# A change to a kernel

A Trainium2 kernel in Tile for eight cores. Each change is traced through the code before it is run; then its result is given, and at the end why.

## The reference

~~~python
import numpy as np
import jax
import jax.numpy as jnp
def _softmax(x, axis=-1):
    return jax.nn.softmax(x, axis=axis)
def _gelu(x):
    return jax.nn.gelu(x, approximate=True)
def _silu(x):
    return jax.nn.silu(x)
def _sigmoid(x):
    return jax.nn.sigmoid(x)
def _layernorm(x, axis=-1, eps=1e-05):
    m = jnp.mean(x, axis=axis, keepdims=True)
    v = jnp.var(x, axis=axis, keepdims=True)
    return (x - m) / jnp.sqrt(v + eps)
def _scatter_add(tgt, idx, src, axis=0):
    return tgt.at[idx].add(src)
def _segment_sum(src, seg, n):
    return jax.ops.segment_sum(src, seg, n)
kernel_name = 'mk_xattn_ffn_d1_seqx_r8_fc8fdf'
def setup_float32(seed: int=0):
    np.random.seed(seed)
    _w = jnp.asarray
    def _rec_inputs():
        import jax
        import jax.numpy as jnp
        _rk = jax.random.key(0)
        x = 7.22e-05 + 1 * jax.random.normal(jax.random.fold_in(_rk, 1), (16, 64, 256), jnp.float32)
        _lenS = 64 - jax.random.randint(jax.random.fold_in(_rk, 7), (16,), 0, max(1, 64 // 4) + 1, jnp.int32)
        _lenS2 = 64 - jax.random.randint(jax.random.fold_in(_rk, 8), (16,), 0, max(1, 64 // 4) + 1, jnp.int32)
        _ctx_2048P = jax.random.normal(jax.random.fold_in(_rk, 11), (16, 16, 256), jnp.float32)
        _ctx_2048c = jax.random.dirichlet(jax.random.fold_in(_rk, 511), 0.3 * jnp.ones((16,), jnp.float32), (16, 64))
        _ctx_2048t = jnp.einsum('bsk,bkd->bsd', _ctx_2048c, _ctx_2048P)
        _ctx_2048t = _ctx_2048t * jax.lax.rsqrt(jnp.mean(jnp.square(_ctx_2048t)) + 1e-12) * 0.953939
        ctx_2048 = 4.13588e-05 + 0.999923 * (_ctx_2048t + 0.3 * jax.random.normal(jax.random.fold_in(_rk, 611), (16, 64, 256), jnp.float32))
        return (x, ctx_2048)
    x, ctx_2048 = _rec_inputs()
    def _L0_xattn_setup():
        import jax, jax.numpy as jnp
        import numpy as np
        N, E, T, H = (8, 64, 256, 8)
        key = jax.random.key(0)
        ks = jax.random.split(key, 6)
        s = 1.0 / np.sqrt(E)
        return {'mask': jax.random.normal(ks[0], (N, E, T), jnp.float32), 'encodings': jax.random.normal(ks[1], (N, E, T), jnp.float32), 'w_in': jax.random.normal(ks[2], (3 * E, E), jnp.float32) * s, 'b_in': jnp.zeros((3 * E,), jnp.float32), 'w_out': jax.random.normal(ks[3], (E, E), jnp.float32) * s, 'b_out': jnp.zeros((E,), jnp.float32), 'w_ct': jax.random.normal(ks[4], (E, E), jnp.float32) * s, 'b_ct': jnp.zeros((E,), jnp.float32), 'local_size': 64}
    _L0_xattn_all = _L0_xattn_setup()
    _L0_xattn_in = {k: v for k, v in _L0_xattn_all.items() if k in ('w_in', 'b_in', 'w_out', 'b_out', 'w_ct', 'b_ct')}
    del _L0_xattn_all
    def _L0_ffn_setup():
        import jax, jax.numpy as jnp
        import numpy as np
        B, S, DIM = (2, 256, 256)
        INTER = 128
        E = 8
        K = 2
        N_SHARED = 1
        ROUTE_SCALE = 1.0
        key = jax.random.key(0)
        ks = jax.random.split(key, 8)
        s_in = 1.0 / np.sqrt(DIM)
        s_hid = 1.0 / np.sqrt(INTER)
        return {'x': jax.random.normal(ks[0], (B, S, DIM), dtype=jnp.float32), 'gate_w': jax.random.normal(ks[1], (E, DIM), dtype=jnp.float32) * s_in, 'w1': jax.random.normal(ks[2], (E, INTER, DIM), dtype=jnp.float32) * s_in, 'w2': jax.random.normal(ks[3], (E, DIM, INTER), dtype=jnp.float32) * s_hid, 'w3': jax.random.normal(ks[4], (E, INTER, DIM), dtype=jnp.float32) * s_in, 'ws1': jax.random.normal(ks[5], (N_SHARED * INTER, DIM), dtype=jnp.float32) * s_in, 'ws2': jax.random.normal(ks[6], (DIM, N_SHARED * INTER), dtype=jnp.float32) * s_hid, 'ws3': jax.random.normal(ks[7], (N_SHARED * INTER, DIM), dtype=jnp.float32) * s_in}
    _L0_ffn_all = _L0_ffn_setup()
    _L0_ffn_in = {k: v for k, v in _L0_ffn_all.items() if k in ('gate_w', 'w1', 'w2', 'w3', 'ws1', 'ws2', 'ws3')}
    del _L0_ffn_all
    return {'x': x, 'ctx_2048': ctx_2048, 'L0_xattn_w_in': _L0_xattn_in['w_in'], 'L0_xattn_b_in': _L0_xattn_in['b_in'], 'L0_xattn_w_out': _L0_xattn_in['w_out'], 'L0_xattn_b_out': _L0_xattn_in['b_out'], 'L0_xattn_w_ct': _L0_xattn_in['w_ct'], 'L0_xattn_b_ct': _L0_xattn_in['b_ct'], 'L0_ffn_gate_w': _L0_ffn_in['gate_w'], 'L0_ffn_w1': _L0_ffn_in['w1'], 'L0_ffn_w2': _L0_ffn_in['w2'], 'L0_ffn_w3': _L0_ffn_in['w3'], 'L0_ffn_ws1': _L0_ffn_in['ws1'], 'L0_ffn_ws2': _L0_ffn_in['ws2'], 'L0_ffn_ws3': _L0_ffn_in['ws3']}
def reference_float32(x, ctx_2048, L0_xattn_w_in, L0_xattn_b_in, L0_xattn_w_out, L0_xattn_b_out, L0_xattn_w_ct, L0_xattn_b_ct, L0_ffn_gate_w, L0_ffn_w1, L0_ffn_w2, L0_ffn_w3, L0_ffn_ws1, L0_ffn_ws2, L0_ffn_ws3):
    import jax
    import jax.numpy as jnp
    def _L0_xattn_ref(mask, encodings, w_in, b_in, w_out, b_out, w_ct, b_ct, local_size):
        import jax, jax.numpy as jnp
        import numpy as np
        N, E, T, H = (8, 64, 256, 8)
        n, e, t = mask.shape
        d = e // H
        x = jnp.transpose(mask, (0, 2, 1))
        qkv = x @ w_in.T + b_in
        q, k, v = jnp.split(qkv, 3, axis=-1)
        q = q.reshape(n, t, H, d)
        k = k.reshape(n, t, H, d)
        v = v.reshape(n, t, H, d)
        scores = jnp.einsum('bqhd,bkhd->bhqk', q, k) / jnp.sqrt(jnp.asarray(d, q.dtype))
        idx = jnp.arange(t)
        band = jnp.abs(idx[:, None] - idx[None, :]) <= local_size
        neg = jnp.asarray(jnp.finfo(scores.dtype).min, scores.dtype)
        scores = jnp.where(band[None, None], scores, neg)
        attn = jax.nn.softmax(scores, axis=-1)
        o = jnp.einsum('bhqk,bkhd->bqhd', attn, v).reshape(n, t, e)
        o = o @ w_out.T + b_out
        o = jnp.transpose(o, (0, 2, 1))
        y = jax.nn.relu(o) * encodings
        out = jnp.einsum('nit,io->not', y, w_ct) + b_ct[None, :, None]
        return out
    def _L0_ffn_ref(x, gate_w, w1, w2, w3, ws1, ws2, ws3):
        import jax, jax.numpy as jnp
        import numpy as np
        B, S, DIM = (2, 256, 256)
        INTER = 128
        E = 8
        K = 2
        N_SHARED = 1
        ROUTE_SCALE = 1.0
        shape = x.shape
        xf = x.reshape(-1, DIM)
        scores = jax.nn.softmax(xf @ gate_w.T, axis=-1)
        weights, idx = jax.lax.top_k(scores, K)
        weights = weights * ROUTE_SCALE
        h = jnp.einsum('td,eid->eti', xf, w1)
        g = jax.nn.silu(h) * jnp.einsum('td,eid->eti', xf, w3)
        eo = jnp.einsum('eti,edi->etd', g, w2)
        comb = jnp.einsum('tke,tk->te', jax.nn.one_hot(idx, E, dtype=xf.dtype), weights)
        y = jnp.einsum('etd,te->td', eo, comb)
        z = jax.nn.silu(xf @ ws1.T) * (xf @ ws3.T) @ ws2.T
        return (y + z).reshape(shape)
    x = x + _L0_xattn_ref(_layernorm(x, axis=-1), ctx_2048, L0_xattn_w_in, L0_xattn_b_in, L0_xattn_w_out, L0_xattn_b_out, L0_xattn_w_ct, L0_xattn_b_ct, 64)
    x = x + _L0_ffn_ref(_layernorm(x, axis=-1), L0_ffn_gate_w, L0_ffn_w1, L0_ffn_w2, L0_ffn_w3, L0_ffn_ws1, L0_ffn_ws2, L0_ffn_ws3)
    return x
_drawn_inputs = setup_float32
def setup_float32(seed=0):
    import zlib
    import numpy as np
    out = dict(_drawn_inputs(seed))
    spreads = {'L0_xattn_b_in': (0.0, 0.1), 'L0_xattn_b_out': (0.0, 0.1), 'L0_xattn_b_ct': (0.0, 0.1)}
    factors = {}
    for name, (base, spread) in spreads.items():
        noise = np.random.default_rng([zlib.crc32(name.encode()), seed]).standard_normal(out[name].shape)
        drawn = base * np.exp(spread * noise) if base else spread * noise
        out[name] = jnp.asarray(drawn.astype(out[name].dtype))
    for name, factor in factors.items():
        out[name] = (out[name] * factor).astype(out[name].dtype)
    return out
def setup_inputs():
    return {k: jnp.asarray(v).astype(jnp.bfloat16) for k, v in setup_float32(0).items()}
def reference(**inputs):
    out = reference_float32(**{k: v.astype(jnp.float32) for k, v in inputs.items()})
    return jax.tree.map(lambda v: v.astype(jnp.bfloat16), out)
~~~

## The kernel

This version passes the check below.

~~~python
from concourse import mybir
from concourse.libnrt import PhysicalAddress, get_dma_mask_from_physical, logical_to_physical_core_id
from concourse.masks import make_identity
F32 = mybir.dt.float32
BF16 = mybir.dt.bfloat16
U32 = mybir.dt.uint32
ALU = mybir.AluOpType
ACTF = mybir.ActivationFunctionType
AX = mybir.AxisListType
ET = mybir.EngineType
LIMIT = 64.0 / 8.0**0.5
def input_shard_spec():
    b = (("core_a", "core_b", "hbm"), None, None)
    return {"x": b, "ctx_2048": b}
def kernel(tc, ins, outs):
    nc = tc.nc
    ins = {k: v[tuple(slice(None) for _ in v.shape)] for k, v in ins.items()}
    out = outs[0][:, :, :]
    with (
        tc.sbuf_pool(name="sb", bufs=1) as sb,
        tc.psum_pool(name="ps", bufs=1) as ps,
        tc.manual_schedule(engines={ET.PE, ET.DVE, ET.Activation, ET.Pool, ET.SP}),
    ):
        _body(tc, nc, ins, out, sb, ps)
def _body(tc, nc, ins, out, sb, ps):
    x = ins["x"].rearrange("b e t -> (b e) t")
    ctx = ins["ctx_2048"].rearrange("b e t -> (b e) t")
    w_in, b_in = ins["L0_xattn_w_in"], ins["L0_xattn_b_in"]
    w_out, b_out = ins["L0_xattn_w_out"], ins["L0_xattn_b_out"]
    w_ct, b_ct = ins["L0_xattn_w_ct"], ins["L0_xattn_b_ct"]
    gate_w = ins["L0_ffn_gate_w"]
    w1, w2, w3 = ins["L0_ffn_w1"], ins["L0_ffn_w2"], ins["L0_ffn_w3"]
    ws1, ws2, ws3 = ins["L0_ffn_ws1"], ins["L0_ffn_ws2"], ins["L0_ffn_ws3"]
    V, S, G, T, Y = nc.vector, nc.scalar, nc.gpsimd, nc.tensor, nc.sync
    def st(shape, dt, name):
        return sb.tile(shape, dt, name=name, tag=name)
    def pS(name, dt=F32):
        return ps.tile([128, 2, 512 if dt == F32 else 1024], dt, name=name, tag="S", bufs=3)
    def pO(c, name, dt=F32):
        return ps.tile([128, 512 if dt == F32 else 1024], dt, name=name, tag=f"o{c}", bufs=1)
    x_sb = st([128, 256], BF16, "x_sb")
    wq = st([128, 2, 64], BF16, "wq")
    wv = st([128, 2, 64], BF16, "wv")
    brow = st([128, 2, 2, 64], BF16, "brow")
    bd4s = st([128, 544], BF16, "bd4s")
    bd4 = bd4s[:, 0:512].rearrange("p (j f) -> p j f", j=4)
    def diag(t, u):
        return t[:].rearrange("p (j f) -> p j f", f=136)[:, :, 64 * u : 64 * u + 64].rearrange(
            "p j (h r) -> p j h r", r=32)[:, :, :, 0:8]
    bd = st([128, 5, 128], BF16, "bd")
    bc = st([128, 3, 1], BF16, "bc")
    bv = bc[:, 2, :]
    gw = st([8, 256], BF16, "gw")
    ctx_sb = st([128, 256], BF16, "ctx_sb")
    w1T = st([128, 2, 1152], BF16, "w1T")
    w3T = st([128, 2, 1152], BF16, "w3T")
    w2T = st([128, 1, 2304], BF16, "w2T")
    S.preload_act_table_set("natural_log_exp_and_others")
    Y.dma_start(out=x_sb[:], in_=x)
    Y.dma_start(out=wq[:], in_=w_in[0:128, :].unsqueeze(1).to_broadcast([128, 2, 64]))
    ones = st([128, 256], BF16, "ones")
    V.memset(ones[:], 1.0)
    V.memset(bd4s[:], 0.0)
    V.memset(brow[:], 0.0)
    for d in range(2):
        Y.dma_start(out=bc[64 * d : 64 * d + 64, :, :], in_=b_in.rearrange("(a e o) -> e a o", a=3, o=1))
    ident = st([128, 128], BF16, "ident")
    make_identity(nc, ident[:])
    G.dma_start(out=wv[0:64, :, :], in_=w_in[128:192, :].unsqueeze(1).to_broadcast([64, 2, 64]))
    G.dma_start(out=wv[64:128, :, :], in_=w_out.unsqueeze(1).to_broadcast([64, 2, 64]))
    def brow_dma(a, src):
        Y.dma_start(out=brow[0:1, a, :, :], in_=src.rearrange("(o u e) -> o u e", o=1, u=1).to_broadcast([1, 2, 64]))
    V.memset(bd[:], 0.0)
    eps = st([128, 1], F32, "eps")
    V.memset(eps[:], 1e-5)
    brow_dma(0, b_out)
    Y.dma_start(out=gw[:], in_=gate_w)
    Y.dma_start(out=ctx_sb[:], in_=ctx)
    for d in range(2):
        Y.dma_start(out=bd[64 * d : 64 * d + 64, 4, 64 * d : 64 * d + 64], in_=w_ct)
    brow_dma(1, b_ct)
    Y.dma_start_transpose(out=w1T[:, :, 0:128], in_=ws1)
    Y.dma_start_transpose(out=w3T[:, :, 0:128], in_=ws3)
    Y.dma_start_transpose(out=w1T[:, :, 128:1152], in_=w1.rearrange("e i d -> (e i) d"))
    Y.dma_start_transpose(out=w3T[:, :, 128:1152], in_=w3.rearrange("e i d -> (e i) d"))
    Y.dma_start_transpose(out=w2T[:, :, 0:256], in_=ws2)
    Y.dma_start_transpose(out=w2T[:, :, 256:2304], in_=w2.rearrange("e d i -> (e d) i"))
    mside = st([128, 64], BF16, "mside")
    mmain = st([128, 128], BF16, "mmain")
    vp = st([128, 2, 4, 4, 32], BF16, "vp")
    vs = st([128, 2, 4, 4, 32], BF16, "vs")
    onesp = st([128, 4, 32], BF16, "onesp")
    oness = st([128, 2, 4, 32], BF16, "oness")
    jmask = st([128, 4], F32, "jmask")
    bqm = st([128, 4], F32, "bqm")
    V.tensor_reduce(out=jmask[:], in_=ident[:].rearrange("p (g j d) -> p j g d", g=4, j=4), axis=AX.XY, op=ALU.add)
    G.tensor_tensor(out=bqm[:], in0=jmask[:], in1=bc[:, 0, :].to_broadcast([128, 4]), op=ALU.mult)
    G.affine_select(out=mmain[:], in_=ones[:, 0:128], pattern=[[1, 128]], compare_op=ALU.is_ge,
                    fill=0.0, base=64, channel_multiplier=-1)
    G.affine_select(out=mmain[:], in_=mmain[:], pattern=[[-1, 128]], compare_op=ALU.is_ge,
                    fill=0.0, base=64, channel_multiplier=1)
    G.affine_select(out=mside[0:64, :], in_=ones[0:64, 0:64], pattern=[[1, 64]], compare_op=ALU.is_ge,
                    fill=0.0, base=0, channel_multiplier=-1)
    G.affine_select(out=mside[64:128, :], in_=ones[64:128, 0:64], pattern=[[-1, 64]], compare_op=ALU.is_ge,
                    fill=0.0, base=0, channel_multiplier=1)
    G.memset(vs[:], 0.0)
    every = st([128, 8, 256], BF16, "every")
    G.memset(every[:], 0.0)
    iota8 = st([128, 8], F32, "iota8")
    G.iota(iota8[:], pattern=[[1, 8]], base=0, channel_multiplier=0, allow_small_or_imprecise_dtypes=True)
    V.memset(onesp[:], 0.0)
    V.memset(oness[:], 0.0)
    for j in range(4):
        V.memset(onesp[:, j, 8 * j : 8 * j + 8], 1.0)
    for a in range(2):
        V.tensor_copy(out=oness[64 * a : 64 * a + 64, a], in_=onesp[64 * a : 64 * a + 64])
    stats1 = st([128, 6], F32, "stats1")
    mv1 = st([128, 2], F32, "mv1")
    stats2 = st([128, 2, 6], F32, "stats2")
    mv2 = st([128, 2], F32, "mv2")
    def ln_rstd(mv, n):
        lv = st([128, 1], F32, "lv" + n)
        rstd = st([128, 1], F32, "rstd" + n)
        S.activation(out=lv[:], in_=mv[:, 1:2], func=ACTF.Ln, bias=eps[:])
        S.activation(out=rstd[:], in_=lv[:], func=ACTF.Exp, scale=-0.5)
        return rstd
    def ln_apply(src, dst, mv, rstd):
        V.tensor_scalar(out=dst, in0=src, scalar1=mv[:, 0:1], scalar2=rstd[:], op0=ALU.subtract, op1=ALU.mult)
    dup = lambda t: t[:].rearrange("p a e -> p (a e)")
    warm = pS("warm")
    def dummy(o, k, start=True):
        n = o.shape[-1]
        for _ in range(k):
            T.matmul(o, ones[:, 0:128], ones[:, 0:n], start=start, stop=True, skip_group_check=True)
    tp = pO(1, "tp", BF16)
    dummy(warm[:, 0, 0:256], 10)
    tp2 = pO(0, "tp2", BF16)
    T.transpose(tp[:, 0:128], dup(wq), ident[:])
    dummy(warm[:, 0, 0:256], 4)
    V.bn_stats(out=stats1[:], in_=x_sb[:])
    V.bn_aggr(out=mv1[:], in_=stats1[:])
    tq = tp[:, 0:128].rearrange("p (a e) -> p a e", a=2)
    tq2 = tp2[:, 0:128].rearrange("p (a e) -> p a e", a=2)
    rstd1 = ln_rstd(mv1, "1")
    hb = [slice(0, 64), slice(64, 128)]
    for d in range(2):
        V.tensor_copy(out=bd[hb[d], 0:2, hb[d]], in_=tq[hb[d]])
    xn = st([128, 256], BF16, "xn")
    ln_apply(x_sb[:], xn[:], mv1, rstd1)
    for d in range(2):
        V.tensor_copy(out=diag(bd4s, d)[hb[d]], in_=tq[hb[d], 0, :].rearrange("p (h j d) -> p j h d", h=2, j=4))
    b2 = brow[:].rearrange("p a b e -> p a (b e)")
    kq = pO(1, "kq")
    qo = [pS(f"qx{j}")[:, 0, 0:256] for j in range(3)] + [kq[:, 256:512]]
    T.transpose(tp2[:, 0:128], dup(wv), ident[:])
    for d in range(2):
        S.copy(out=bd[hb[d], 2:4, hb[d]], in_=tq2[hb[d]])
    T.matmul(kq[:, 0:256], bd[:, 1, :], xn[:], start=True, stop=True)
    for j in range(3):
        T.matmul(qo[j], bd4[:, j, :], xn[:], start=True, stop=True)
    V.memset(vp[:], 0.0)
    kT = st([128, 256], BF16, "kT")
    qm = st([128, 4, 256], BF16, "qm")
    gwT = st([128, 2, 2, 8], BF16, "gwT")
    V.tensor_copy(out=kT[:], in_=kq[:, 0:256])
    T.matmul(qo[3], bd4[:, 3, :], xn[:], start=True, stop=True)
    def q_act(j):
        S.activation(out=qm[:, j, :], in_=qo[j], func=ACTF.Identity, bias=bqm[:, j : j + 1])
    def q_dve(j):
        V.tensor_scalar_add(out=qm[:, j, :], in0=qo[j], scalar1=bqm[:, j : j + 1])
    q_act(0)
    q_dve(1)
    q_act(2)
    q_dve(3)
    SC = 1.0 / (8.0 ** 0.5)
    lnD = st([128, 256], F32, "lnD")
    rD = st([128, 256], F32, "rD")
    on = st([128, 256], BF16, "on")
    yT = st([128, 256], BF16, "yT")
    x2 = st([128, 256], F32, "x2")
    nb = st([128, 1], F32, "nb")
    bcol = st([128, 1], F32, "bcol")
    bctx = st([128, 256], BF16, "bctx")
    x2p = {}
    def x2_0(c):
        cs = slice(128 * c, 128 * c + 128)
        T.matmul(x2p[c], b2[:, 1, :], ones[:, 0:128], start=True, stop=False, skip_group_check=True)
        T.matmul(x2p[c], ident[:], x_sb[:, cs], start=False, stop=False, skip_group_check=True)
        T.matmul(x2p[c], bd[:, 4, :], bctx[:, cs], start=False, stop=False, skip_group_check=True)
    def x2_1(c):
        cs = slice(128 * c, 128 * c + 128)
        T.matmul(x2p[c], bd[:, 4, :], yT[:, cs], start=False, stop=True, skip_group_check=True)
    babs = st([128, 1], F32, "babs")
    def attention(n):
        od = {}
        started = set()
        def od_of(c):
            if c not in od:
                od[c] = pO(c, f"od{c}{n}")
            return od[c][:, 0:256].rearrange("p (a q) -> p a q", a=2)
        def pv_mm(c, g, dst, lhs, rhs, qs, last):
            first = (c, g) not in started
            started.add((c, g))
            T.matmul(od_of(c)[32 * g : 32 * g + 32, dst, qs], lhs, rhs, start=first, stop=last, skip_group_check=True)
        def s_mm(out, r, j, ks, qs):
            T.matmul(out, kT[r, ks], qm[r, j, qs], start=True, stop=True)
        def s_main(c, jp):
            ss = [pS(f"s{c}{jp}{pr}{n}") for pr in range(2)]
            cs = slice(128 * c, 128 * c + 128)
            for jj in range(2):
                for g in range(4):
                    s_mm(ss[g // 2][:, g % 2, 128 * jj : 128 * jj + 128], slice(32 * g, 32 * g + 32), 2 * jp + jj, cs, cs)
            return ss
        def s_side():
            ss = [pS(f"ss{pr}{n}") for pr in range(2)]
            for j in range(4):
                for g in range(4):
                    r = slice(32 * g, 32 * g + 32)
                    o_ = ss[g // 2][:, g % 2, 64 * j : 64 * j + 64]
                    s_mm(o_[0:64], r, j, slice(128, 192), slice(64, 128))
                    s_mm(o_[64:128], r, j, slice(64, 128), slice(128, 192))
            return ss
        def e(ss, mask, w, nm_):
            pms = []
            for pr in range(2):
                src = ss[pr][:, :, 0:256]
                p0 = st([128, 2, 256], BF16, f"p0{nm_}{pr}")
                pm = st([128, 2, 256], BF16, f"pm{nm_}{pr}")
                S.activation(out=p0[:], in_=src, func=ACTF.Exp, scale=SC)
                V.tensor_tensor(out=pm[:].rearrange("p g (j f) -> p (g j) f", f=w),
                                in0=p0[:].rearrange("p g (j f) -> p (g j) f", f=w),
                                in1=mask[:].unsqueeze(1).to_broadcast([128, 512 // w, w]), op=ALU.mult)
                pms.append(pm)
            return pms
        def v_main(pms, c, jp):
            for jj in range(2):
                j = 2 * jp + jj
                for dst in (1, 0):
                    for g in range(4):
                        pv_mm(c, g, dst, vp[:, c, g, j, :] if dst == 0 else onesp[:, j, :],
                              pms[g // 2][:, g % 2, 128 * jj : 128 * jj + 128], slice(0, 128),
                              j == 3 and dst == 0)
        def v_side(pms, a):
                for j in range(4):
                    for dst in (1, 0):
                        for g in range(4):
                            pv_mm(a, g, dst, vs[:, a, g, j, :] if dst == 0 else oness[:, a, j, :],
                                  pms[g // 2][:, g % 2, 64 * j : 64 * j + 64], slice(64 - 64 * a, 128 - 64 * a),
                                  False)
        def norm_a(c):
            cs = slice(128 * c, 128 * c + 128)
            S.activation(out=lnD[:, cs], in_=od_of(c)[:, 1], func=ACTF.Ln)
            S.activation(out=rD[:, cs], in_=lnD[:, cs], func=ACTF.Exp, scale=-1.0)
        def norm_b(c):
            cs = slice(128 * c, 128 * c + 128)
            V.tensor_tensor(out=on[:, cs], in0=od_of(c)[:, 0], in1=rD[:, cs], op=ALU.mult)
        po = {}
        def proj_a(c):
            cs = slice(128 * c, 128 * c + 128)
            T.matmul(po[c][:, 0, 0:128], bd[:, 3, :], on[:, cs], start=True, stop=True)
        def proj_b(c):
            cs = slice(128 * c, 128 * c + 128)
            V.scalar_tensor_tensor(out=yT[:, cs], in0=po[c][:, 0, 0:128], scalar=nb[:], in1=ctx_sb[:, cs],
                                   op0=ALU.max, op1=ALU.mult)
        def proj_c(c):
            V.bn_stats(out=stats2[:, c, :], in_=x2p[c])
            S.copy(out=x2[:, 128 * c : 128 * c + 128], in_=x2p[c])
        qkmax = st([128, 2], F32, "qkmax")
        pv = pO(0, "pv")
        dummy(pv[:, 384:512], 4)
        s0 = s_main(0, 0)
        V.tensor_reduce(out=qkmax[:, 0:1], in_=kT[:], axis=AX.X, op=ALU.max, apply_absolute_value=True)
        for c in range(2):
            cs = slice(128 * c, 128 * c + 128)
            T.matmul(pv[:, cs], xn[:, cs], bd[:, 2, :], start=True, stop=True)
        T.matmul(pv[:, 256:257], bd[:, 3, :], bv, start=True, stop=False)
        T.matmul(pv[:, 256:257], b2[:, 0, :], ones[:, 0:1], start=False, stop=True)
        qu = pO(1, "qu")
        T.matmul(qu[:, 0:256], bd[:, 0, :], xn[:], start=True, stop=True)
        for c in range(2):
            T.matmul(qu[:, 256 + 8 * c : 264 + 8 * c], gw[:, 128 * c : 128 * c + 128], ident[0:8, 0:8],
                     start=True, stop=True)
        vpf = vp[:].rearrange("p c g j f -> p (c g) (j f)")
        vsrc = pv[:, 0:256].rearrange("p (cg j d) -> p cg j d", cg=8, j=4)
        for j in range(4):
            V.tensor_copy(out=vpf[:, :, 40 * j : 40 * j + 8], in_=vsrc[:, :, j, :])
        V.tensor_scalar_mul(out=nb[:], in0=pv[:, 256:257], scalar1=-1.0)
        G.tensor_copy(out=vs[0:64, 0], in_=vp[0:64, 1])
        G.tensor_copy(out=vs[64:128, 1], in_=vp[64:128, 0])
        G.tensor_scalar(out=bcol[:], in0=nb[:], scalar1=-1.0, scalar2=None, op0=ALU.mult)
        G.tensor_scalar(out=bctx[:], in0=ctx_sb[:], scalar1=bcol[:], scalar2=None, op0=ALU.mult)
        s1 = s_side()
        V.tensor_reduce(out=qkmax[:, 1:2], in_=qu[:, 0:256], axis=AX.X, op=ALU.max, apply_absolute_value=True)
        p0 = e(s0, mmain, 128, "a")
        p1 = e(s1, mside, 64, "c")
        s2 = s_main(0, 1)
        od_of(0)
        dummy(od[0][:, 384:512], 10)
        v_main(p0, 0, 0)
        p2 = e(s2, mmain, 128, "b")
        s3 = s_main(1, 0)
        v_side(p1, 0)
        V.tensor_reduce(out=babs[:], in_=bc[:, 0, :], axis=AX.X, op=ALU.max, apply_absolute_value=True)
        gpv = qu[:, 256:272].rearrange("p (c e) -> p c e", c=2)
        V.tensor_copy(out=gwT[:, :, 0, :], in_=gpv)
        V.tensor_scalar_mul(out=gwT[:, :, 1, :], in0=gpv, scalar1=-0.5)
        p3 = e(s3, mmain, 128, "d")
        s4 = s_main(1, 1)
        v_main(p2, 0, 1)
        od_of(1)
        dummy(od[1][:, 384:512], 1)
        v_side(p1, 1)
        for c in range(2):
            po[c] = pS(f"po{c}{n}")
            x2p[c] = po[c][:, 1, 0:128]
            x2_0(c)
        dummy(od[1][:, 384:512], 4, False)
        wm = pS("wm")
        p4 = e(s4, mmain, 128, "e")
        norm_a(0)
        v_main(p3, 1, 0)
        norm_b(0)
        v_main(p4, 1, 1)
        proj_a(0)
        norm_a(1)
        proj_b(0)
        dummy(wm[:, 0, 0:128], 5)
        x2_1(0)
        norm_b(1)
        dummy(wm[:, 0, 0:128], 6)
        proj_a(1)
        proj_b(1)
        proj_c(0)
        dummy(wm[:, 0, 0:128], 6)
        x2_1(1)
        proj_c(1)
        dummy(wm[:, 0, 0:128], 6)
        return qkmax
    qkmax = attention("")
    prod = st([128, 1], F32, "prod")
    pmax = st([1, 1], F32, "pmax")
    flag = st([1, 1], mybir.dt.int32, "flag")
    G.tensor_tensor(out=babs[:], in0=babs[:], in1=qkmax[:, 1:2], op=ALU.add)
    G.tensor_tensor(out=prod[:], in0=qkmax[:, 0:1], in1=babs[:], op=ALU.mult)
    G.tensor_reduce(out=pmax[:], in_=prod[:], axis=AX.C, op=ALU.max)
    G.tensor_scalar(out=flag[:], in0=pmax[:], scalar1=LIMIT, scalar2=None, op0=ALU.is_gt)
    def tail(ds, o):
        S.activation(out=lnD[:], in_=ds[:], func=ACTF.Ln)
        S.activation(out=rD[:], in_=lnD[:], func=ACTF.Exp, scale=-1.0)
        V.tensor_tensor(out=on[:], in0=o, in1=rD[:], op=ALU.mult)
        pt = pS("ptf")
        T.matmul(pt[:, 0, 0:256], bd[:, 3, :], on[:], start=True, stop=True)
        V.scalar_tensor_tensor(out=yT[:], in0=pt[:, 0, 0:256], scalar=nb[:], in1=ctx_sb[:], op0=ALU.max, op1=ALU.mult)
        pt = pS("ptx")
        for c in range(2):
            x2p[c] = pt[:, c, 0:128]
            x2_0(c)
            x2_1(c)
            V.bn_stats(out=stats2[:, c, :], in_=x2p[c])
            S.copy(out=x2[:, 128 * c : 128 * c + 128], in_=x2p[c])
    unsafe = nc.values_load(flag[0:1, 0:1], min_val=0, max_val=1)
    with tc.If(unsafe != 0):
        _row_max_fallback(nc, st, pS, pO, ident, ones, kT, qm, vp, tail)
    xn2 = st([128, 256], BF16, "xn2")
    V.bn_aggr(out=mv2[:], in_=stats2[:])
    rstd2 = ln_rstd(mv2, "2")
    S.preload_act_table_set("silu_and_others")
    wm = pS("wm2")
    xnT = [st([128, 128], BF16, f"xnT{c}") for c in range(2)]
    dummy(wm[:, 0, 0:128], 8)
    xtp = [pO(c, f"xtp{c}", BF16) for c in range(2)]
    for c in range(2):
        cs = slice(128 * c, 128 * c + 128)
        ln_apply(x2[:, cs], xn2[:, cs], mv2, rstd2)
        T.transpose(xtp[c][:, 0:128], xn2[:, cs], ident[:])
    for c in range(2):
        V.tensor_copy(out=xnT[c][:], in_=xtp[c][:, 0:128])
    grp = [[1, 2, 3, 4], [5, 0], [6, 7, 8]]
    gs = [slice(0, 512), slice(512, 768), slice(768, 1152)]
    hs = [pS("h0"), None, pS("h2")]
    def h_mm(gi, a, c):
        w = (w1T, w3T)[a]
        for k, e in enumerate(grp[gi]):
            T.matmul(hs[gi][:, a, 128 * k : 128 * k + 128], w[:, c, e * 128 : (e + 1) * 128], xnT[c][:],
                     start=c == 0 and k == 0 and (gi != 1 or a == 0), stop=c == 1 and k == len(grp[gi]) - 1, skip_group_check=True)
    m8 = st([128, 8], F32, "m8")
    nmh = st([128, 1], F32, "nmh")
    t8 = st([128, 8], F32, "t8")
    den = st([128, 8], F32, "den")
    r8 = st([128, 8], F32, "r8")
    p8 = st([128, 8], F32, "p8")
    sm = st([128, 1], F32, "sm")
    rs = st([128, 1], F32, "rs")
    lr = st([128, 8], F32, "lr")
    cb = st([128, 8], F32, "cb")
    comb = st([128, 9], BF16, "comb")
    ix = st([128, 8], U32, "ix")
    sl = st([128, 9 * 128], BF16, "sl")
    u = st([128, 9 * 128], BF16, "u")
    gT = st([128, 9 * 128], BF16, "gT")
    cbs = st([128, 9 * 128], BF16, "cbs")
    def wid(gi):
        return 128 * len(grp[gi])
    def silu(gi):
        S.activation(out=sl[:, gs[gi]], in_=hs[gi][:, 0, 0 : wid(gi)], func=ACTF.Silu)
    def umul(gi):
        V.tensor_tensor(out=u[:, gs[gi]], in0=sl[:, gs[gi]], in1=hs[gi][:, 1, 0 : wid(gi)], op=ALU.mult)
    h_mm(0, 0, 0)
    pg = [pO(0, "pg0"), pO(1, "pg1")]
    for a in range(2):
        for c in range(2):
            T.matmul(pg[a][:, 0:16], xnT[c][:], gwT[:, c].rearrange("p a e -> p (a e)"), start=(c == 0), stop=(c == 1))
    h_mm(0, 1, 0)
    h_mm(0, 0, 1)
    h_mm(0, 1, 1)
    V.tensor_reduce(out=nmh[:], in_=pg[0][:, 8:16], axis=AX.X, op=ALU.min)
    S.activation(out=t8[:], in_=pg[1][:, 0:8], func=ACTF.Tanh, bias=nmh[:], scale=0.5)
    hs[1] = pO(1, "h1")[:].rearrange("p (a f) -> p a f", a=2)
    for c in range(2):
        for a in range(2):
            h_mm(1, a, c)
    h_mm(2, 0, 0)
    V.max(out=m8[:], in_=pg[0][:, 0:8])
    V.max_index(out=ix[:], in_max=m8[:], in_values=pg[0][:, 0:8])
    V.tensor_scalar(out=lr[:], in0=iota8[:], scalar1=ix[:, 0:1], scalar2=None, op0=ALU.is_equal)
    V.tensor_scalar(out=den[:], in0=t8[:], scalar1=-1.0, scalar2=1.0, op0=ALU.mult, op1=ALU.add)
    V.scalar_tensor_tensor(out=cb[:], in0=iota8[:], scalar=ix[:, 1:2], in1=lr[:], op0=ALU.is_equal, op1=ALU.add)
    V.reciprocal(out=r8[:], in_=den[:])
    V.scalar_tensor_tensor(out=comb[:, 1:9], in0=r8[:], scalar=0.5, in1=cb[:], op0=ALU.subtract, op1=ALU.mult)
    V.tensor_scalar(out=p8[:], in0=r8[:], scalar1=-0.5, scalar2=0.0, op0=ALU.add, op1=ALU.add, accum_out=sm[:])
    silu(0)
    silu(1)
    cS = pS("cS")
    cB = [cS[:, 0], pO(0, "cB1"), cS[:, 1]]
    def cb_mm(gi):
        for k, e in enumerate(grp[gi]):
            T.matmul(cB[gi][:, 128 * k : 128 * k + 128], comb[:, e : e + 1].to_broadcast([128, 128]), ident[:],
                     start=True, stop=True)
    cb_mm(0)
    V.tensor_copy(out=comb[:, 0:1], in_=sm[:])
    cb_mm(1)
    umul(0)
    umul(1)
    S.copy(out=cbs[:, gs[0]], in_=cB[0])
    S.copy(out=cbs[:, gs[1]], in_=cB[1][:, 0:256])
    h_mm(2, 1, 0)
    for a in range(2):
        h_mm(2, a, 1)
    cb_mm(2)
    silu(2)
    V.tensor_tensor(out=gT[:, gs[0]], in0=u[:, gs[0]], in1=cbs[:, gs[0]], op=ALU.mult)
    V.tensor_tensor(out=gT[:, gs[1]], in0=u[:, gs[1]], in1=cbs[:, gs[1]], op=ALU.mult)
    V.reciprocal(out=rs[:], in_=sm[:])
    umul(2)
    S.copy(out=cbs[:, gs[2]], in_=cB[2][:, 0:384])
    V.tensor_tensor(out=gT[:, gs[2]], in0=u[:, gs[2]], in1=cbs[:, gs[2]], op=ALU.mult)
    py = pS("py")
    order = [e for g in grp for e in g]
    for n, k in enumerate([0, 1, 2, 3, 4, 5, 6, 7, 8]):
        e = order[k]
        T.matmul(py[:, 0, 0:256], gT[:, 128 * k : 128 * k + 128], w2T[:, 0, 256 * e : 256 * e + 256],
                 start=(n == 0), stop=(n == 8))
    yo = st([128, 256], BF16, "yo")
    V.scalar_tensor_tensor(out=yo[:], in0=py[:, 0, 0:256], scalar=rs[:], in1=x2[:], op0=ALU.mult, op1=ALU.add)
    ov = out.rearrange("(r b) e t -> (b e) r t", r=8)
    with tc.collective(replica_groups=[list(range(8))], shared_outs=[every[:]], sems=1) as cc:
        (recv,) = cc.sems
        for arm in tc.SwitchCoreId([ET.Pool]):
            rank = arm.logical % 8
            phys = [
                logical_to_physical_core_id(arm.logical - rank + r, arm.node_id_4, trn_type="TRN2") for r in range(8)
            ]
            root = PhysicalAddress.from_phys(phys[0])
            masks = [get_dma_mask_from_physical(p, phys[0]) for p in phys]
            if rank:
                cc.remote_dma(every[:, rank, :], yo[:], remote_sem=recv, pid=root.pnc, routing_id=arm.pa.rid,
                              dma_engine_mask=masks[rank])
            else:
                cc.wait_entry_barrier(synchronizes=[every[:]])
                cc.wait_inc(recv, sum(bin(m).count("1") for m in masks[1:]), acquire=[every[:]])
    Y.dma_start(out=ov[:, 0], in_=yo[:])
    Y.dma_start(out=ov[:, 1:8], in_=every[:, 1:8])
def _row_max_fallback(nc, st, pS, pO, ident, ones, kT, qm, vp, tail):
    V, S, G, T = nc.vector, nc.scalar, nc.gpsimd, nc.tensor
    band = st([128, 2, 256], BF16, "band")
    G.memset(band[:], 1.0)
    for c in range(2):
        for sg in (1, -1):
            G.affine_select(out=band[:, c, :], in_=band[:, c, :], pattern=[[-sg, 256]], compare_op=ALU.is_ge,
                            fill=0.0, base=64 + sg * 128 * c, channel_multiplier=sg)
    off = st([128, 2, 256], F32, "off")
    V.tensor_scalar(out=off[:], in0=band[:], scalar1=-1.0, scalar2=1e30, op0=ALU.add, op1=ALU.mult)
    jm = st([128, 4], F32, "jm")
    V.tensor_reduce(out=jm[:], in_=ident[:].rearrange("p (g j d) -> p j g d", g=4, j=4), axis=AX.XY, op=ALU.add)
    km = st([128, 4, 256], BF16, "km")
    for j in range(4):
        V.tensor_scalar_mul(out=km[:, j, :], in0=kT[:], scalar1=jm[:, j : j + 1])
    qa = st([128, 256], BF16, "qa")
    qf = st([128, 256], F32, "qf")
    V.tensor_reduce(out=qf[:], in_=qm[:].rearrange("p j q -> p q j"), axis=AX.X, op=ALU.add)
    V.tensor_copy(out=qa[:], in_=qf[:])
    nmq = st([128, 2, 4, 32], BF16, "nmq")
    V.memset(nmq[:], 0.0)
    t = st([128, 4, 256], F32, "fbt")
    m = st([128, 2, 2], F32, "fbm")
    for jp in range(2):
        for pr in range(2):
            for c in range(2):
                s = pS(f"fb{jp}{pr}{c}")
                for gg in range(2):
                    r = slice(64 * pr + 32 * gg, 64 * pr + 32 * gg + 32)
                    T.matmul(s[:, gg, :], qa[r, 128 * c : 128 * c + 128],
                             km[r, 2 * jp : 2 * jp + 2, :].rearrange("p j k -> p (j k)"), start=True, stop=True)
                V.tensor_tensor(out=t[:], in0=s[:].rearrange("p g (j k) -> p (g j) k", j=2),
                                in1=off[:, c, :].unsqueeze(1).to_broadcast([128, 4, 256]), op=ALU.add)
                V.tensor_reduce(out=m[:].rearrange("p g j -> p (g j)"), in_=t[:], axis=AX.X, op=ALU.max)
                dst = nmq[:, c, 2 * pr : 2 * pr + 2, :].rearrange("p g (j r) -> p g j r", r=8)[:, :, 2 * jp : 2 * jp + 2, :]
                V.tensor_scalar_mul(out=dst[:, :, :, 0], in0=m[:], scalar1=-1.0)
                V.scalar_tensor_tensor(out=dst[:, :, :, 1], in0=m[:], scalar=-1.0, in1=dst[:, :, :, 0],
                                       op0=ALU.mult, op1=ALU.subtract)
    nmp = pS("nmp", BF16)
    for c in range(2):
        T.transpose(nmp[:, 0, 128 * c : 128 * c + 128], nmq[:, c].rearrange("p g r -> p (g r)"), ident[:])
    nm = st([128, 4, 256], BF16, "nm")
    for j in range(4):
        V.tensor_scalar_mul(out=nm[:, j, :], in0=nmp[:, 0, 0:256], scalar1=jm[:, j : j + 1])
    ds = st([128, 256], F32, "fbds")
    V.memset(ds[:], 0.0)
    od = pS("fbod")
    d, o = od[:, 0], od[:, 1, 0:256]
    for jp in range(2):
        for c in range(2):
            for pr in range(2):
                s = pS(f"fs{jp}{c}{pr}")
                for gg in range(2):
                    r = slice(64 * pr + 32 * gg, 64 * pr + 32 * gg + 32)
                    for l, src, first in ((kT[r, 128 * c : 128 * c + 128], qm, True), (ones[r, 0:128], nm, False)):
                        T.matmul(s[:, gg, :], l, src[r, 2 * jp : 2 * jp + 2, :].rearrange("p j k -> p (j k)"),
                                 start=first, stop=not first)
                cl = st([128, 2, 512], F32, "fbc")
                p = st([128, 4, 256], BF16, "fbp")
                V.tensor_scalar_min(out=cl[:], in0=s[:], scalar1=200.0)
                S.activation(out=p[:].rearrange("p a q -> p (a q)"), in_=cl[:].rearrange("p a q -> p (a q)"),
                             func=ACTF.Exp, scale=8.0**-0.5)
                V.tensor_tensor(out=p[:], in0=p[:], in1=band[:, c, :].unsqueeze(1).to_broadcast([128, 4, 256]),
                                op=ALU.mult)
                for gg in range(2):
                    g = 2 * pr + gg
                    gs = slice(32 * g, 32 * g + 32)
                    T.matmul(d[gs, :], ones[:, 0:32], p[:, 2 * gg : 2 * gg + 2, :].rearrange("p a q -> p (a q)"),
                             start=c == 0, stop=c == 1, skip_group_check=True)
                    for jj in range(2):
                        T.matmul(o[gs, :], vp[:, c, g, 2 * jp + jj, :], p[:, 2 * gg + jj, :],
                                 start=jp == 0 and c == 0 and jj == 0, stop=jp == 1 and c == 1 and jj == 1,
                                 skip_group_check=True)
        for jj in range(2):
            V.scalar_tensor_tensor(out=ds[:], in0=d[:, 256 * jj : 256 * jj + 256], scalar=jm[:, 2 * jp + jj : 2 * jp + jj + 1],
                                   in1=ds[:], op0=ALU.mult, op1=ALU.add)
    tail(ds, o)
~~~

## The check

Each version is built for the chip and then run in the instruction-level simulator with its race detector on. The run must end, and the outputs must be finite and agree with the reference within bounds. A version can fail by a data race, a semaphore race, a deadlock, NaN or inf, wrong values, a read of memory that it has not written, or a refusal by the build. The simulator fills memory that was never written with NaN and refuses most reads of bytes that still belong to an earlier tile. Tile gives a tile its slot at its first write; tiles of one tag take their slots in the order in which the code first writes them, while other ready work may be reordered; a deadlock over slots is found when the kernel is built. The race detector takes semaphore waits and drains, with what follows from them, as order. Queue order serves between TensorE's matmuls and transposes, except in the row-tile case below; on another engine it does not order a compute instruction's write after an earlier compute instruction's read, whatever the distance. It also counts as data races, when nothing orders them, two engines on one PSUM bank and 32-partition quadrant, reads included; two matmuls from different row tiles of one tiling mode into one bank and quadrant; and two Pool instructions in which different Q7 cores both read or both write the same 16 partitions, the cores being counted from each operand's start partition. A wait on an engine's compute instruction covers its earlier compute instructions. Most reads of SBUF or PSUM bytes last written under another tensor's name are refused, padding included.

## Change 1, to the kernel above

~~~diff
--- before.py
+++ after.py
@@ -104,8 +104,9 @@
     G.affine_select(out=mside[64:128, :], in_=ones[64:128, 0:64], pattern=[[-1, 64]], compare_op=ALU.is_ge,
                     fill=0.0, base=0, channel_multiplier=1)
     G.memset(vs[:], 0.0)
-    every = st([128, 8, 256], BF16, "every")
-    G.memset(every[:], 0.0)
+    every = [st([128, 4, 256], BF16, f"every{side}") for side in range(2)]
+    for ev in every:
+        G.memset(ev[:], 0.0)
     iota8 = st([128, 8], F32, "iota8")
     G.iota(iota8[:], pattern=[[1, 8]], base=0, channel_multiplier=0, allow_small_or_imprecise_dtypes=True)
     V.memset(onesp[:], 0.0)
@@ -463,8 +464,7 @@
     yo = st([128, 256], BF16, "yo")
     V.scalar_tensor_tensor(out=yo[:], in0=py[:, 0, 0:256], scalar=rs[:], in1=x2[:], op0=ALU.mult, op1=ALU.add)
     ov = out.rearrange("(r b) e t -> (b e) r t", r=8)
-    with tc.collective(replica_groups=[list(range(8))], shared_outs=[every[:]], sems=1) as cc:
-        (recv,) = cc.sems
+    with tc.collective(replica_groups=[list(range(8))], shared_outs=[ev[:] for ev in every], sems=2) as cc:
         for arm in tc.SwitchCoreId([ET.Pool]):
             rank = arm.logical % 8
             phys = [
@@ -473,13 +473,17 @@
             root = PhysicalAddress.from_phys(phys[0])
             masks = [get_dma_mask_from_physical(p, phys[0]) for p in phys]
             if rank:
-                cc.remote_dma(every[:, rank, :], yo[:], remote_sem=recv, pid=root.pnc, routing_id=arm.pa.rid,
+                side, slot = divmod(rank, 4)
+                cc.remote_dma(every[side][:, slot, :], yo[:], remote_sem=cc.sems[side], pid=root.pnc, routing_id=arm.pa.rid,
                               dma_engine_mask=masks[rank])
             else:
-                cc.wait_entry_barrier(synchronizes=[every[:]])
-                cc.wait_inc(recv, sum(bin(m).count("1") for m in masks[1:]), acquire=[every[:]])
+                cc.wait_entry_barrier(synchronizes=[ev[:] for ev in every])
+                for side in range(2):
+                    cc.wait_inc(cc.sems[side], sum(bin(m).count("1") for m in masks[4 * side :][(not side) : 4]),
+                                acquire=[every[side][:]])
     Y.dma_start(out=ov[:, 0], in_=yo[:])
-    Y.dma_start(out=ov[:, 1:8], in_=every[:, 1:8])
+    Y.dma_start(out=ov[:, 1:4], in_=every[0][:, 1:4])
+    Y.dma_start(out=ov[:, 4:8], in_=every[1][:])
 def _row_max_fallback(nc, st, pS, pO, ident, ones, kT, qm, vp, tail):
     V, S, G, T = nc.vector, nc.scalar, nc.gpsimd, nc.tensor
     band = st([128, 2, 256], BF16, "band")
~~~

### Trace

1. Hunks in order.
 - Set-up: `every` [128, 8, 256] becomes a list of two [128, 4, 256] BF16 tiles named `every0` and `every1`, each memset on Pool.
 - Collective head: `shared_outs` lists two access patterns, `sems` goes from 1 to 2, and the unpacking `(recv,) = cc.sems` goes.
 - Sender arm: the destination is `every[side][:, slot, :]` and the semaphore is `cc.sems[side]`.
 - Root arm: the barrier names both tiles, and two `wait_inc` calls replace one.
 - Output: the DMA of `ov[:, 1:8]` is split into `ov[:, 1:4]` and `ov[:, 4:8]`.

2. Names and space. `st` uses the name as the tag, and the pool has `bufs=1`, so `every0` and `every1` each get a slot of their own, provided that no other tile has those names; none does. Each is 4·256·2 = 2048 bytes per partition, together 4096, which is what one [8, 256] BF16 tile took. The total does not grow. The `side` in the list comprehension does not leak, and `every` is not read between set-up and the collective. The loop variable `ev` hides nothing.

3. First writes. `for ev in every: G.memset(ev[:], 0.0)` writes all 2048 bytes of both tiles on all 128 partitions, under their own names. Pool may write SBUF. Could the two memsets conflict on different Q7 cores? Both start at partition 0, so core k serves partitions 16k to 16k+15 in each, and the byte ranges are disjoint. No pair of different cores meets the same partitions. Their neighbours, `G.memset(vs[:], 0.0)` and `G.iota(iota8[:], ...)`, also start at partition 0 and touch other tiles.

4. Sender indices. `side, slot = divmod(rank, 4)`:
 - rank 1 gives (0, 1);
 - rank 3 gives (0, 3);
 - rank 4 gives (1, 0);
 - rank 7 gives (1, 3).
 Seven senders have seven distinct destinations, all with slot below 4. The source `yo[:]` is [128, 256] BF16, and `every[side][:, slot, :]` is [128, 256] BF16. Slot 0 of `every0` is the only one without a sender, as slot 0 of the old tile was. Does a sender's `side` disagree with the tile whose semaphore it raises? Both indices are the same variable, so the data for `every1` raises `cc.sems[1]`.

5. Wait counts. The expression is `masks[4 * side :][(not side) : 4]`, and its operator order and boolean slice need evaluating. For side 0, `masks[0:]` is all eight; `not 0` is True, which serves as index 1, so `[1:4]` gives masks of ranks 1, 2, 3. For side 1, `masks[4:]` is ranks 4 to 7; `not 1` is False, index 0, so `[0:4]` gives all four. Thus the two sets are exactly those that rank // 4 sends to each side, and their union is the old `masks[1:]`. A sender passes `masks[rank]` as its engine mask, and the root counts the bits of the same list entries; `phys` is built from `arm.logical - rank + r`, which is the same base on all cores of the group. So a threshold neither exceeds what arrives, which would hang, nor falls short of it.

6. Could one semaphore be met by different increments? With two senders in flight on one semaphore, an intermediate value does not say which bytes landed; the Trainium skill's DMA page warns of this for a wait short of the total. Here each wait is for the full sum of its side: side 0 needs every engine of ranks 1 to 3, side 1 every engine of ranks 4 to 7. Nobody else raises either semaphore, and each is waited on once. The order of the two waits does not matter, since neither set of senders depends on the root having passed the other wait.

7. Entry barrier. A remote write into the root must come after the root's memset. `cc.wait_entry_barrier(synchronizes=[ev[:] for ev in every])` names both tiles, and `shared_outs=[ev[:] for ev in every]` declares both to the collective. Was one tile left out, so that a remote write to `every1` could race with its memset? Both lists run over the whole of `every`. The barrier stands once, before both waits, as the single one did.

8. Acquire and the output reads. `acquire=[every[side][:]]` is evaluated with side 0, then 1, in a Python loop that unrolls, so each tile is acquired by the wait that counts its own senders. `Y.dma_start(out=ov[:, 1:4], in_=every[0][:, 1:4])` reads slots 1 to 3 after the acquire of `every0`; `Y.dma_start(out=ov[:, 4:8], in_=every[1][:])` reads four slots after the acquire of `every1`. Tile orders SP behind Pool for each tile by name. On a core with rank above 0, these reads see the zeros of the memset, which is written memory, as the old read did.

9. Output placement. `ov` has r as its middle axis: `ov[:, 1:4]` is r = 1, 2, 3 from slots 1, 2, 3; `ov[:, 4:8]` is r = 4..7 from slots 0..3 of `every1`, which hold ranks 4..7. Shapes are [128, 3, 256] and [128, 4, 256] on both sides. With `ov[:, 0]` from `yo`, the three writes cover eight disjoint parts of the output, so no two DMAs need an order. Partition is dim 0 of each SBUF pattern, and each read stays within its row.

10. Builder use of `cc.sems`. It was unpacked from an iterable of one; indexing it with 0 and 1 needs an ordinary sequence of two, which `sems=2` requests. No printed line contradicts this. Two more semaphore or tile handles do not approach any limit that the Trainium skill gives.

11. Weighing. The riskiest new access is the DMA read of `every[1][:]` after the remote writes of ranks 4 to 7. It is closed by the side 1 `wait_inc` on `cc.sems[1]`, whose slice gives exactly masks 4 to 7, with `acquire=[every[side][:]]` on that tile. Destinations, counts, barrier and output slices agree. What remains is how the builder takes two shared tiles, which the list form of the arguments suggests it accepts. The forecast is that the version passes.

Verdict before the run: it passes the check (chance of passing: 91 in 100).

### Result

The version passed the check.

## Why change 1 passed

A near version gave wrong values:

~~~text
AssertionError: relative error 6.856293e-01 > 2e-2
assert 0.6856293451543672 < 0.02
~~~

From that version to this one:

~~~diff
--- before.py
+++ after.py
@@ -105,6 +105,7 @@
                     fill=0.0, base=0, channel_multiplier=1)
     G.memset(vs[:], 0.0)
-    every = st([128, 8, 256], BF16, "every")
-    G.memset(every[:], 0.0)
+    every = [st([128, 4, 256], BF16, f"every{side}") for side in range(2)]
+    for ev in every:
+        G.memset(ev[:], 0.0)
     iota8 = st([128, 8], F32, "iota8")
     G.iota(iota8[:], pattern=[[1, 8]], base=0, channel_multiplier=0, allow_small_or_imprecise_dtypes=True)
@@ -464,6 +465,5 @@
     V.scalar_tensor_tensor(out=yo[:], in0=py[:, 0, 0:256], scalar=rs[:], in1=x2[:], op0=ALU.mult, op1=ALU.add)
     ov = out.rearrange("(r b) e t -> (b e) r t", r=8)
-    with tc.collective(replica_groups=[list(range(8))], shared_outs=[every[:]], sems=1) as cc:
-        (recv,) = cc.sems
+    with tc.collective(replica_groups=[list(range(8))], shared_outs=[ev[:] for ev in every], sems=2) as cc:
         for arm in tc.SwitchCoreId([ET.Pool]):
             rank = arm.logical % 8
@@ -474,12 +474,15 @@
             masks = [get_dma_mask_from_physical(p, phys[0]) for p in phys]
             if rank:
-                w = 256 if rank < 4 else 16
-                cc.remote_dma(every[:, rank, 0:w], yo[:, 0:w], remote_sem=recv, pid=root.pnc, routing_id=arm.pa.rid,
+                side, slot = divmod(rank, 4)
+                cc.remote_dma(every[side][:, slot, :], yo[:], remote_sem=cc.sems[side], pid=root.pnc, routing_id=arm.pa.rid,
                               dma_engine_mask=masks[rank])
             else:
-                cc.wait_entry_barrier(synchronizes=[every[:]])
-                cc.wait_inc(recv, sum(bin(m).count("1") for m in masks[1:]), acquire=[every[:]])
+                cc.wait_entry_barrier(synchronizes=[ev[:] for ev in every])
+                for side in range(2):
+                    cc.wait_inc(cc.sems[side], sum(bin(m).count("1") for m in masks[4 * side :][(not side) : 4]),
+                                acquire=[every[side][:]])
     Y.dma_start(out=ov[:, 0], in_=yo[:])
-    Y.dma_start(out=ov[:, 1:8], in_=every[:, 1:8])
+    Y.dma_start(out=ov[:, 1:4], in_=every[0][:, 1:4])
+    Y.dma_start(out=ov[:, 4:8], in_=every[1][:])
 def _row_max_fallback(nc, st, pS, pO, ident, ones, kT, qm, vp, tail):
     V, S, G, T = nc.vector, nc.scalar, nc.gpsimd, nc.tensor
~~~

The riskiest place is the pairing of data, semaphore and count on each side. It is held by `side, slot = divmod(rank, 4)`, used for both destination and semaphore, and by `masks[4 * side :][(not side) : 4]`, which counts ranks 1 to 3 for side 0 and 4 to 7 for side 1.

By default `cc.wait_inc` only announces the gain. This core's later reads and writes of the buffers in `acquire=` do the waiting. So the DMA of `every[0][:, 1:4]` waits for side 0's count and that of `every[1][:]` for side 1's. After the join, the largest count over the arms applies, and the join pads the other arms up to it.

The near version's fault was amount, not order: `w = 256 if rank < 4 else 16`. Ranks 4 to 7 sent 16 of 256 columns, and the old `every` kept memset zeros in the other 240, which the output DMA then copied. Four of eight blocks with 240/256 of their columns zero give a relative error of about sqrt(0.5 · 0.9375) = 0.685 if the blocks have like energy; the message says 0.6856. The message names no columns, so the link is by this arithmetic. Here `every[side][:, slot, :]` and `yo[:]` carry whole rows, so no column that the root's output DMAs read stays zero; slot 0 of `every0` does, and nothing reads it.

The trace in hindsight. Steps 4 and 5 decided it: full-width operands, matching destinations and counts. Recounted: 3 + 4 = 7 senders, 2048 bytes per tile, 4096 together, as before.

Step 8 gives a wrong mechanism: "Tile orders SP behind Pool for each tile by name". The announced wait executes nothing on Pool; the SP DMAs that read the acquired tiles wait for the counts. Step 6's talk of "the root having passed the other wait" rests on the same picture: the root is not held at either one, and its conclusion that the order does not matter stands.

Step 10 guessed that `cc.sems` can be indexed, and step 11 that two shared tiles are accepted; the pass settles both for the build and the simulator. Step 10's "Two more semaphore or tile handles" is one more of each: `sems` goes from 1 to 2, and one tile becomes two. No run on a chip is shown.

To carry over. When a gathered buffer is split over two semaphores, check per side that destination, semaphore, count and acquired tile use the same rank set, and that each send covers the full width that is later read, since a prior memset turns unsent columns into finite wrong values.
